# A change to a kernel

A Trainium2 kernel in raw Bass. Each change is traced through the code before it is run; then its result is given, and at the end why.

## The inputs

From the reference program:

~~~python
kernel_name = 'mk_xattn_ffn_d1_seqx_r8_d59c8d'
~~~

The reference program's inputs, by name, type and shape:

~~~text
x: float32 [64, 64, 256]
ctx_1024: float32 [64, 64, 128]
fside_BxSx2_0: float32 [64, 64, 2]
L0_xattn_Wq: float32 [256, 256]
L0_xattn_Wkv: float32 [128, 512]
L0_xattn_Wout: float32 [256, 256]
L0_xattn_bout: float32 [256]
L0_ffn_Wg: float32 [8, 256]
L0_ffn_W1: float32 [8, 176, 256]
L0_ffn_W2: float32 [8, 176, 256]
L0_ffn_W3: float32 [8, 256, 176]
~~~

## The kernel

This version passes the check below. Parts that the changes do not touch are left out, as marked.

~~~python
import math
from contextlib import ExitStack
import numpy as np
import concourse.bass as bass
from concourse import mybir
P = 128
ALU = mybir.AluOpType
ACT = mybir.ActivationFunctionType
F32 = mybir.dt.float32
BF16 = mybir.dt.bfloat16
I32 = mybir.dt.int32
U32 = mybir.dt.uint32
AX_X = mybir.AxisListType.X
MAGIC = 1.5 * 2.0 ** 23
EPS = 1e-5
class Turn:
    def __init__(self, i, c, u=2):
        self.i, self.c, self.u = i, c, u
    def plus(self, d):
        return Turn(self.i, self.c + d, self.u)
    def times(self, m, d=0):
        return self.i * (self.u * m) + (self.c * m + d)
    @property
    def n(self):
        return self.times(1)
    def slot(self, ring):
        return self.c % ring
    def round(self, ring):
        return self.i * (self.u // ring) + self.c // ring
    @property
    def par(self):
        return self.slot(2)
    @property
    def half(self):
        return self.round(2)
    def within(self, end):
        return not isinstance(self.i, int) or 0 <= self.n < end
def xattn_ffn_kernel(nc, x, ctx_in, pos, Wq, Wkv, Wout, bout, Wg, W1, W2, W3, out):
    B, N, D = x.shape
    CD = ctx_in.shape[2]
    E, H, _ = W1.shape
    TOKENS = B * N
    T = TOKENS // P
    KC = D // P
    HEADS, HD = 32, 8
    GH = 8
    G = HEADS // GH
    GW = GH * HD
    SCALE = float(np.float32(1.0) / np.sqrt(np.float32(HD)))
    HA = 96
    HB = H - HA
    OVER = HA - HB
    RC = TOKENS + P
    NBLK = 2 * TOKENS // P + E - 1
    SPARE = E - 1
    RW = D + 1
    NOWHERE = 1 << 20
    assert N == 64 and P == 2 * N and T % 2 == 0 and NBLK % 4 == 3 and CD == P and D == 2 * P
    x_rows = x.rearrange("b n d -> (b n) d")
# ... lines 60 to 62 left out
    routed = nc.dram_tensor("routed_rows", (E * RC + SPARE * P, RW), F32, kind="Internal").ap()
    results = nc.dram_tensor("result_rows", (2 * TOKENS, D), F32, kind="Internal").ap()
    with ExitStack() as es:
        def sb(name, shape, dt=F32):
            return es.enter_context(nc.sbuf_tensor(name, shape, dt))
        def sem(name):
            return es.enter_context(nc.semaphore(name))
        banks = [es.enter_context(nc.psum_tensor(f"bank{n}", [P, 512], F32)) for n in range(8)]
        ps_l, ps_pt, ps_qk, ps_vo, ps_nd, ps_tr = banks[0:2], banks[2:4], banks[4], banks[5], banks[6], banks[7]
        xres = sb("xres", [P, T, D])
        ctx_sb = sb("ctx_sb", [P, 2, CD])
        xn = sb("xn", [P, 2, D])
        stats = sb("stats", [P, 2, 6])
        mv1 = sb("mv1", [P, 2, 2])
        rstd1 = sb("rstd1", [P, 2])
        mv2 = sb("mv2", [P, 2, 2])
        rstd2 = sb("rstd2", [P, 2])
# ... lines 80 to 85 left out
        rot = sb("rot", [P, 512])
        kT = sb("kT", [P, 2, G, N])
        qbd = sb("qbd", [P, 2, G, P])
        km = sb("km", [P, 2, G, GH, N])
        vst = sb("vst", [P, 2, 2 * HEADS // 2, 32])
        rowmax = sb("rowmax", [P, 2, GH])
        shifted = sb("shifted", [P, 2, 512])
# ... lines 93 to 96 left out
        xs = sb("xs", [P, 2, 2, RW])
        x2T = sb("x2T", [P, D])
        top8 = sb("top8", [P, 8])
        idx8 = sb("idx8", [P, 8], U32)
        idxf = sb("idxf", [P, 2])
        onehot = sb("onehot", [P, 2, E])
        chosen = sb("chosen", [P, E], BF16)
        seen = sb("seen", [P, E], BF16)
        place = sb("place", [P, E])
        place2 = sb("place2", [P, 2, E])
        slotf = sb("slotf", [P, 2])
        slots = sb("slots", [P, 2, 2], I32)
        topv = sb("topv", [P, T, 2])
        ident = sb("ident", [P, P])
        tri = sb("tri", [P, P], BF16)
        ones_bf = sb("ones_bf", [P, P], BF16)
# ... lines 113 to 115 left out
        bout_sb = sb("bout_sb", [P, D])
# ... lines 117 to 123 left out
        region = sb("region", [P, E])
# ... lines 125 to 134 left out
        wgT = sb("wgT", [P, KC, E])
# ... lines 136 to 156 left out
        RB = 4
# ... lines 158 to 170 left out
        in_tile = [sem("in_even"), sem("in_odd")]
# ... lines 172 to 179 left out
        stats1_done, mv1_done, rstd1_done, xn_done, xb_done = (
            sem(s) for s in ("stats1_done", "mv1_done", "rstd1_done", "xn_done", "xb_done"))
        eps1_done, eps2_done = sem("eps1_done"), sem("eps2_done")
        xT_done, xT_sb, qk_done, v_done, v_sb = (sem(s) for s in ("xT_done", "xT_sb", "qk_done", "v_done", "v_sb"))
        rope_done, rot_done = sem("rope_done"), sem("rot_done")
        kT_done, kT_sb, qT_done, qT_sb, km_done = (sem(s) for s in ("kT_done", "kT_sb", "qT_done", "qT_sb", "km_done"))
        l_done, max_done, shift_done, exp_done, pt_done, pt_sb, pv_done = (
            sem(s) for s in ("l_done", "max_done", "shift_done", "exp_done", "pt_done", "pt_sb", "pv_done"))
        rden_done, norm_done, out_done, x1_done = (sem(s) for s in ("rden_done", "norm_done", "out_done", "x1_done"))
        stats2_done, mv2_done, rstd2_done, x2n_done = (
            sem(s) for s in ("stats2_done", "mv2_done", "rstd2_done", "x2n_done"))
        x2T_done, x2T_sb, gate_done, top_done, rank_done, rank_read, slot_done = (
            sem(s) for s in ("x2T_done", "x2T_sb", "gate_done", "top_done", "rank_done", "rank_read", "slot_done"))
        route_step = sem("route_step")
        chosen_done = sem("chosen_done")
        scattered = [sem("scattered_even"), sem("scattered_odd")]
# ... lines 196 to 208 left out
        N_POOL_CONST, N_DVE_CONST, N_W = 9, 13, 6
        NWT = E * KC * 2 + E
# ... lines 211 to 234 left out
        def apart(eng):
            eng.sem_inc(waits_over, 1)
        def wait_past(eng, semaphore, value):
            if not (isinstance(value, int) and value <= 0):
                eng.wait_ge(semaphore, value)
        def pipeline(eng, body):
            def do(stage, t, *args):
                if t.within(T):
                    stage(t, *args)
            for c in range(-3, 3):
                body(do, Turn(0, c))
            with eng.Fori(1, (T - 4) // 2) as i:
                body(do, Turn(i, 1))
                body(do, Turn(i, 2))
            for c in range(T - 3, T + 2):
                body(do, Turn(0, c))
        def blocks(eng, body, before, after, prepare=None):
            def do(stage, b):
                if b.within(NBLK):
                    stage(b)
            for c in range(-before, 7):
                body(do, Turn(0, c, 4))
            with eng.Fori(1, (NBLK - 7) // 4) as i:
                if prepare:
                    prepare(i)
                for c in range(3, 7):
                    body(do, Turn(i, c, 4))
            for c in range(NBLK - 4, NBLK + after):
                body(do, Turn(0, c, 4))
        def upto(value):
            return min(value, T) if isinstance(value, int) else value
        @block.sync
        def _(sp):
            def load_tile(t):
                wait_past(sp, xn_done, t.n - 1)
                apart(sp)
                wait_past(sp, xT_done, t.n - 1)
                apart(sp)
                sp.dma_start(xres[:, bass.ds(t.n, 1), :].rearrange("p a d -> p (a d)"),
                             x_rows[bass.ds(t.times(P), P), :]).then_inc(in_tile[t.par], 16)
                sp.dma_start(ctx_sb[:, t.par, :], ctx_rows[bass.ds(t.times(P), P), :]).then_inc(in_tile[t.par], 16)
            load_tile(Turn(0, 0))
            sp.dma_start(wkv_raw[:], Wkv).then_inc(w_in, 16)
# ... lines 278 to 325 left out
        def _(pool):
# ... lines 327 to 355 left out
            def rstd_of_x1(t):
                pool.wait_ge(mv2_done, t.n + 1)
                wait_past(pool, rstd2_done, t.n)
                apart(pool)
                nc.gpsimd.tensor_scalar(var_eps2[:], mv2[:, t.par, 1:2], EPS, None, ALU.add).then_inc(eps2_done, 1)
                pool.wait_ge(eps2_done, t.n + 1)
                wait_past(pool, x2n_done, t.times(3))
                nc.gpsimd.tensor_tensor(rstd2[:, t.par:t.par + 1], var_eps2[:], minus_half[:], ALU.pow)\
                    .then_inc(rstd2_done, 1)
            def add_bias(t):
                pool.wait_ge(w_in, 16 * N_W)
                pool.wait_ge(xn_done, t.n + 1)
                xt = xres[:, bass.ds(t.n, 1), :].rearrange("p a d -> p (a d)")
                nc.gpsimd.tensor_tensor(xt, xt, bout_sb[:], ALU.add).then_inc(xb_done, 1)
            def rotate(t):
                pool.wait_ge(rope_done, t.n + 1)
                wait_past(pool, qT_done, t.n)
                nc.gpsimd.tensor_tensor(rot[:], rope_a[:], rope_b[:], ALU.add).then_inc(rot_done, 1)
            def mask_keys(t):
                pool.wait_ge(kT_sb, t.n + 1)
                wait_past(pool, l_done, t.times(G, -G))
                for g in range(G):
                    nc.gpsimd.tensor_tensor(km[:, t.par, g], kT[:, t.par, g].unsqueeze(1).broadcast_to([P, GH, N]),
                                            mask[:].unsqueeze(2).broadcast_to([P, GH, N]), ALU.mult)\
                        .then_inc(km_done, 1)
            def scatter(t):
                pool.wait_ge(slot_done, t.n + 1)
                apart(pool)
                for k in range(2):
                    nc.gpsimd.indirect_dma_start(
                        routed[:, :], bass.IndirectOffsetOnAxis(ap=slots[:, t.par, k:k + 1], axis=0),
                        xs[:, t.par, k, :], None).then_inc(scattered[t.par], 16)
            pool.wait_ge(dve_const, N_DVE_CONST)
            def body(do, t):
                do(mask_keys, t.plus(1))
                do(scatter, t.plus(-3))
                do(rotate, t.plus(2))
                do(rstd_of_x, t.plus(3))
                do(add_bias, t.plus(2))
                do(rstd_of_x1, t.plus(-1))
            pipeline(pool, body)
            scatter(Turn(0, T - 1))
            def take_dest(b):
                pool.wait_ge(blk_in[b.slot(RB)], b.round(RB) * 16 + 16)
                wait_past(pool, y_out[b.slot(RB)], b.round(RB) * 16)
                apart(pool)
                nc.gpsimd.tensor_copy(blk_dest[:, b.slot(RB):b.slot(RB) + 1], xb[:, b.slot(RB), D:RW])\
                    .then_inc(dest_done, 1)
# ... lines 404 to 414 left out
            def ffn_body(do, b):
                do(take_dest, b)
                do(store_block, b.plus(-2))
            blocks(pool, ffn_body, 0, 2)
        @block.vector
        def _(dve):
            V = nc.vector
            def stats_of_x(t):
                dve.wait_ge(in_tile[t.par], t.half * 32 + 32)
                wait_past(dve, mv1_done, t.n)
                apart(dve)
                V.bn_stats(stats[:, 0, :], xres[:, bass.ds(t.n, 1), :].rearrange("p a d -> p (a d)"))\
                    .then_inc(stats1_done, 1)
                dve.wait_ge(stats1_done, t.n + 1)
                wait_past(dve, xn_done, t.n - 1)
                apart(dve)
                V.bn_aggr(mv1[:, t.par, :], stats[:, 0, :]).then_inc(mv1_done, 1)
            def normalise_x(t):
                dve.wait_ge(rstd1_done, t.n + 1)
                wait_past(dve, xT_done, t.n - 1)
                V.tensor_scalar(xn[:, t.par, :], xres[:, bass.ds(t.n, 1), :].rearrange("p a d -> p (a d)"),
                                mv1[:, t.par, 0:1], rstd1[:, t.par:t.par + 1], ALU.subtract, ALU.mult)\
                    .then_inc(xn_done, 1)
            def rope(t):
                dve.wait_ge(qk_done, t.n + 1)
                wait_past(dve, rot_done, t.n)
                cos = cos_t[:, bass.ds(t.n, 1), :].rearrange("p a c -> p (a c)")
                V.tensor_tensor(rope_a[:].rearrange("p (s c) -> p s c", c=4),
                                ps_qk[:].rearrange("p (s c) -> p s c", c=4),
                                cos.unsqueeze(1).broadcast_to([P, P, 4]), ALU.mult)
                for i in range(2):
                    sn = sin_t[:, bass.ds(t.n, 1), i, :].rearrange("p a c -> p (a c)")
                    o = rope_b[:].rearrange("p (s i h c) -> p s i h c", s=2 * G, i=2, c=4)[:, :, i]
                    q = ps_qk[:].rearrange("p (s i h c) -> p s i h c", s=2 * G, i=2, c=4)[:, :, 1 - i]
                    ins = V.tensor_tensor(o, q, sn.unsqueeze(1).unsqueeze(1).broadcast_to([P, 2 * G, GH, 4]), ALU.mult)
                ins.then_inc(rope_done, 1)
            def shift(t, g):
                l = ps_l[g % 2][:].rearrange("p (h k) -> p h k", k=N)
                dve.wait_ge(l_done, t.times(G, g + 1))
                wait_past(dve, shift_done, t.times(G, g - 1))
                V.tensor_reduce(rowmax[:, g % 2, :], l, AX_X, ALU.max).then_inc(max_done, 1)
                dve.wait_ge(max_done, t.times(G, g + 1))
                wait_past(dve, exp_done, t.times(G, g - 1))
                V.tensor_tensor(shifted[:, g % 2, :].rearrange("p (h k) -> p h k", k=N), l,
                                rowmax[:, g % 2, :].unsqueeze(2).broadcast_to([P, GH, N]), ALU.subtract)\
                    .then_inc(shift_done, 1)
            def normalise_attn(t):
                dve.wait_ge(pv_done, t.times(2, 2))
                wait_past(dve, norm_done, t.n)
                V.reciprocal(rden[:], ps_nd[:, D:2 * D]).then_inc(rden_done, 1)
                dve.wait_ge(rden_done, t.n + 1)
                wait_past(dve, out_done, t.n)
                V.tensor_tensor(attnT[:], ps_nd[:, 0:D], rden[:], ALU.mult).then_inc(norm_done, 1)
            def residual(t):
                xt = xres[:, bass.ds(t.n, 1), :].rearrange("p a d -> p (a d)")
                dve.wait_ge(out_done, t.n + 1)
                dve.wait_ge(xb_done, t.n + 1)
                V.tensor_tensor(xt, ps_vo[:, 0:D], xt, ALU.add).then_inc(x1_done, 1)
                dve.wait_ge(x1_done, t.n + 1)
                wait_past(dve, mv2_done, t.n)
                apart(dve)
                V.bn_stats(stats[:, 1, :], xt).then_inc(stats2_done, 1)
                dve.wait_ge(stats2_done, t.n + 1)
                wait_past(dve, x2n_done, t.times(3))
                apart(dve)
                V.bn_aggr(mv2[:, t.par, :], stats[:, 1, :]).then_inc(mv2_done, 1)
            def normalise_x1(t):
                xt = xres[:, bass.ds(t.n, 1), :].rearrange("p a d -> p (a d)")
                dve.wait_ge(rstd2_done, t.n + 1)
                wait_past(dve, scattered[t.par], t.half * 32)
                wait_past(dve, x2T_done, t.n)
                for k in range(2):
                    V.tensor_scalar(xs[:, t.par, k, 0:D], xt, mv2[:, t.par, 0:1], rstd2[:, t.par:t.par + 1],
                                    ALU.subtract, ALU.mult).then_inc(x2n_done, 1)
                V.tensor_copy(xs[:, t.par, :, D:RW],
                              dest[:, bass.ds(t.n, 1), :].rearrange("p a k -> p (a k)").unsqueeze(2))\
                    .then_inc(x2n_done, 1)
            def choose(t):
                scores = ps_tr[:, 0:E]
                dve.wait_ge(gate_done, t.n + 1)
                wait_past(dve, slot_done, t.n)
                apart(dve)
                V.max(top8[:], scores).then_inc(route_step, 1)
                dve.wait_ge(route_step, t.times(6, 1))
                apart(dve)
                V.max_index(idx8[:], top8[:], scores).then_inc(route_step, 1)
                V.tensor_copy(topv[:, bass.ds(t.n, 1), :].rearrange("p a k -> p (a k)"), top8[:, 0:2])
                dve.wait_ge(route_step, t.times(6, 2))
                V.tensor_copy(idxf[:], idx8[:, 0:2]).then_inc(route_step, 1)
                dve.wait_ge(route_step, t.times(6, 3))
                V.tensor_tensor(onehot[:], iota_e[:].unsqueeze(1).broadcast_to([P, 2, E]),
                                idxf[:].unsqueeze(2).broadcast_to([P, 2, E]), ALU.is_equal).then_inc(route_step, 1)
                dve.wait_ge(route_step, t.times(6, 4))
                wait_past(dve, rank_done, t.n)
                V.tensor_tensor(chosen[:], onehot[:, 0, :], onehot[:, 1, :], ALU.add).then_inc(top_done, 1)
            def allot(t):
                dve.wait_ge(rank_done, t.n + 1)
                wait_past(dve, chosen_done, t.n)
                V.tensor_tensor(place[:], ps_tr[:, E:2 * E], region[:], ALU.add).then_inc(rank_read, 1)
                V.tensor_tensor(seen[:], seen[:], chosen[:], ALU.add).then_inc(chosen_done, 1)
                dve.wait_ge(rank_read, t.n + 1)
                V.tensor_tensor(place2[:], onehot[:], place[:].unsqueeze(1).broadcast_to([P, 2, E]), ALU.mult)\
                    .then_inc(route_step, 1)
                dve.wait_ge(route_step, t.times(6, 5))
                V.tensor_reduce(slotf[:], place2[:], AX_X, ALU.add).then_inc(route_step, 1)
                dve.wait_ge(route_step, t.times(6, 6))
                V.tensor_copy(slots[:, t.par, :], slotf[:]).then_inc(slot_done, 1)
            steps = [0]
            def step(ins):
                steps[0] += 1
                ins.then_inc(dve_step, 1)
                dve.wait_ge(dve_step, steps[0])
# ... lines 527 to 558 left out
            V.tensor_scalar(af, af, 3.1415925, -3.1415925, ALU.min, ALU.max).then_inc(rope_tables, 1)
            dve.wait_ge(rope_tables, 4)
            def body(do, t):
                do(normalise_x1, t.plus(-2))
                do(shift, t, 1)
                do(normalise_attn, t.plus(-1))
                do(shift, t, 2)
                do(stats_of_x, t.plus(3))
                do(rope, t.plus(2))
                do(shift, t, 3)
                do(choose, t.plus(-2))
                do(normalise_x, t.plus(3))
                do(residual, t.plus(-1))
                do(shift, t.plus(1), 0)
                do(allot, t.plus(-2))
            pipeline(dve, body)
            dve.wait_ge(cnt_done, 1)
            tabs = [0]
            def tab(ins):
                tabs[0] += 1
                ins.then_inc(tab_step, 1)
                dve.wait_ge(tab_step, tabs[0])
# ... lines 581 to 619 left out
            def copy_y(b):
                dve.wait_ge(y_done, b.n + 1)
                wait_past(dve, y_out[b.slot(RB)], b.round(RB) * 16)
                V.tensor_copy(y_sb[:, b.slot(RB), :], ps_y[b.par][:, 0:D]).then_inc(y_copied, 1)
# ... lines 624 to 645 left out
        def _(act):
            S = nc.scalar
# ... lines 648 to 658 left out
                                           ps_vo[64 * o:64 * o + 64, D:2 * D].rearrange(
                                               "p (j q d) -> p j q d", q=2, d=HD)[:, :, q], ACT.Copy)
                ins.then_inc(v_sb, 1)
            def copy_kT(t):
                act.wait_ge(kT_done, t.n + 1)
                wait_past(act, km_done, t.times(G, -G))
                for b in range(2):
                    ins = S.activation(kT[64 * b:64 * b + 64, t.par], ps_tr[0:64, :].rearrange(
                        "p (g b k) -> p g b k", g=G, b=2)[:, :, b], ACT.Copy)
                ins.then_inc(kT_sb, 1)
            def copy_qT(t):
                act.wait_ge(qT_done, t.n + 1)
                wait_past(act, l_done, t.times(G, -G))
                for b in range(2):
                    ins = S.activation(qbd[64 * b:64 * b + 64, t.par, :, 64 * b:64 * b + 64], ps_tr[0:64, :].rearrange(
                        "p (g b k) -> p g b k", g=G, b=2)[:, :, b], ACT.Copy)
                ins.then_inc(qT_sb, 1)
            def exponential(t, g):
                act.wait_ge(shift_done, t.times(G, g + 1))
                wait_past(act, pt_done, t.times(G, g - 1))
                S.activation(expd[:, g % 2, :], shifted[:, g % 2, :], ACT.Exp, scale=SCALE).then_inc(exp_done, 1)
            def copy_pT(t, g):
                act.wait_ge(pt_done, t.times(G, g + 1))
                wait_past(act, pv_done, t.times(2, g // 2 - 1))
                S.activation(pT[:, g, :], ps_pt[g % 2][:], ACT.Copy).then_inc(pt_sb, 1)
            def copy_x2T(t):
                act.wait_ge(x2T_done, t.n + 1)
                wait_past(act, gate_done, t.n)
                S.activation(x2T[:], ps_tr[:, 0:D], ACT.Copy).then_inc(x2T_sb, 1)
# ... lines 688 to 695 left out
                .then_inc(wg_sb, 1)
            act.wait_ge(dve_const, N_DVE_CONST)
            def body(do, t):
                do(copy_kT, t.plus(1))
                do(exponential, t, 1)
                do(copy_xT, t.plus(2))
                do(copy_pT, t, 0)
                do(copy_qT, t.plus(1))
                do(exponential, t, 2)
                do(copy_v, t.plus(1))
                do(copy_pT, t, 1)
                do(copy_x2T, t.plus(-2))
                do(exponential, t, 3)
                do(copy_pT, t, 2)
                do(exponential, t.plus(1), 0)
                do(copy_pT, t, 3)
            pipeline(act, body)
            for n in range(0, NWT, 2):
                act.wait_ge(wt_done, n + 1)
# ... lines 715 to 726 left out
            def ffn_body(do, b):
                do(silu, b)
                do(copy_xbT, b.plus(1))
# ... lines 730 to 738 left out
        def _(pe):
            M = nc.tensor
            def transpose_x(t):
                pe.wait_ge(xn_done, t.n + 1)
                pe.wait_ge(in_tile[t.par], t.half * 32 + 32)
                wait_past(pe, kT_sb, t.n)
                for c in range(KC):
                    M.transpose(ps_tr[:, c * P:(c + 1) * P], xn[:, t.par, c * P:(c + 1) * P], ident[:])
                M.transpose(ps_tr[:, D:D + P], ctx_sb[:, t.par, :], ident[:]).then_inc(xT_done, 1)
# ... lines 748 to 759 left out
                        ins = M.matmul(ps_vo[64 * o:64 * o + 64, D + b * P:D + (b + 1) * P],
                                       xT[:, t.par, D + 64 * b:D + 64 * b + 64], wv_p[:, o, :], start=True, stop=True)
                ins.then_inc(v_done, 1)
            def transpose_rot(first, done):
                apart(pe)
                for g in range(G):
                    ins = M.transpose(ps_tr[0:GW, g * P:(g + 1) * P], rot[:, first + g * GW:first + (g + 1) * GW],
                                      ident[:])
                ins.then_inc(done, 1)
            def transpose_k(t):
                pe.wait_ge(rot_done, t.n + 1)
                wait_past(pe, qT_sb, t.n)
                wait_past(pe, rank_read, t.n - 3)
                transpose_rot(D, kT_done)
            def transpose_q(t):
                pe.wait_ge(kT_sb, t.n + 1)
                pe.wait_ge(xT_sb, upto(t.n + 2))
                transpose_rot(0, qT_done)
            def logits(t, g):
                pe.wait_ge(km_done, t.times(G, g + 1))
                if g == 0:
                    pe.wait_ge(qT_sb, t.n + 1)
                wait_past(pe, shift_done, t.times(G, g - 1))
                M.matmul(ps_l[g % 2][:], qbd[:, t.par, g, :], km[:, t.par, g].rearrange("p h k -> p (h k)"),
                         start=True, stop=True).then_inc(l_done, 1)
# ... lines 785 to 808 left out
            def project_out(t):
                pe.wait_ge(norm_done, t.n + 1)
                pe.wait_ge(v_sb, upto(t.n + 3))
                for c in range(KC):
                    ins = M.matmul(ps_vo[:, 0:D], attnT[:, c * P:(c + 1) * P], wout_sb[:, c, :],
                                   start=(c == 0), stop=(c == KC - 1))
                ins.then_inc(out_done, 1)
            def transpose_x1(t):
                pe.wait_ge(x2n_done, t.times(3, 3))
                pe.wait_ge(qT_sb, upto(t.n + 4))
                wait_past(pe, rank_read, t.n)
                for c in range(KC):
                    ins = M.transpose(ps_tr[:, c * P:(c + 1) * P], xs[:, t.par, 0, c * P:(c + 1) * P], ident[:])
                ins.then_inc(x2T_done, 1)
            def score(t):
                pe.wait_ge(x2T_sb, t.n + 1)
                for c in range(KC):
                    ins = M.matmul(ps_tr[:, 0:E], x2T[:, c * P:(c + 1) * P], wgT[:, c, :],
                                   start=(c == 0), stop=(c == KC - 1))
                ins.then_inc(gate_done, 1)
            def rank(t):
                pe.wait_ge(top_done, t.n + 1)
                wait_past(pe, chosen_done, t.n)
                M.matmul(ps_tr[:, E:2 * E], tri[:], chosen[:], start=True, stop=False)
                M.matmul(ps_tr[:, E:2 * E], ones_bf[:], seen[:], start=False, stop=True).then_inc(rank_done, 1)
            pe.wait_ge(pool_const, N_POOL_CONST)
            pe.wait_ge(w_in, 16 * N_W)
            for c in range(KC):
# ... lines 837 to 839 left out
            pe.wait_ge(dve_const, N_DVE_CONST)
            def body(do, t):
                do(logits, t, 2)
                do(transpose_k, t.plus(1))
                do(transpose_p, t, 0)
                do(transpose_x, t.plus(2))
                do(attend, t.plus(-1), 1)
                do(logits, t, 3)
                do(transpose_q, t.plus(1))
                do(transpose_p, t, 1)
                do(project_v, t.plus(1))
                do(project_qk, t.plus(2))
                do(transpose_x1, t.plus(-2))
                do(logits, t.plus(1), 0)
                do(transpose_p, t, 2)
                do(attend, t, 0)
                do(score, t.plus(-2))
                do(project_out, t.plus(-1))
                do(logits, t.plus(1), 1)
                do(transpose_p, t, 3)
                do(rank, t.plus(-2))
            pipeline(pe, body)
            pe.wait_ge(chosen_done, T)
            pe.wait_ge(x1_done, T)
# ... lines 864 to 895 left out
            def load_experts(i):
                pe.load(ahead, exp_i[0:1, bass.ds(i * RB, 2 * RB)])
                experts[:] = [pe.snap(r, min_val=0, max_val=E - 1) for r in ahead]
# ... lines 899 to 936 left out
_INS = ['x', 'ctx_1024', 'fside_BxSx2_0', 'L0_xattn_Wq', 'L0_xattn_Wkv', 'L0_xattn_Wout', 'L0_xattn_bout',
        'L0_ffn_Wg', 'L0_ffn_W1', 'L0_ffn_W2', 'L0_ffn_W3']
def kernel(**inputs):
# ... lines 940 to 945 left out
    for name in _INS:
        a = _np.ascontiguousarray(inputs[name])
        arrays[f"in_{name}_dram"] = a
        args.append(nc.dram_tensor(f"in_{name}_dram", a.shape, _mybir.dt.from_np(a.dtype), kind="ExternalInput").ap())
    args.append(nc.dram_tensor("out_0_dram", (64, 64, 256), _mybir.dt.float32, kind="ExternalOutput").ap())
# ... lines 951 to 954 left out
~~~

## The check

Each version is built for the chip and then run in the instruction-level simulator with its race detector on. The run must end, and the outputs must be finite and agree with the reference within bounds. A version can fail by a data race, a semaphore race, a deadlock, NaN or inf, wrong values, a read of memory that it has not written, or a refusal by the build. The simulator fills memory that was never written with NaN and refuses most reads of bytes that still belong to an earlier tile.

## Change 1, to the kernel above

~~~diff
--- before.py
+++ after.py
@@ -70,6 +70,7 @@
         banks = [es.enter_context(nc.psum_tensor(f"bank{n}", [P, 512], F32)) for n in range(8)]
         ps_l, ps_pt, ps_qk, ps_vo, ps_nd, ps_tr = banks[0:2], banks[2:4], banks[4], banks[5], banks[6], banks[7]
         xres = sb("xres", [P, T, D])
+        x_sb = sb("x_sb", [P, 2, D])
         ctx_sb = sb("ctx_sb", [P, 2, CD])
         xn = sb("xn", [P, 2, D])
         stats = sb("stats", [P, 2, 6])
@@ -98,13 +99,11 @@
         x2T = sb("x2T", [P, D])
         top8 = sb("top8", [P, 8])
         idx8 = sb("idx8", [P, 8], U32)
-        idxf = sb("idxf", [P, 2])
         onehot = sb("onehot", [P, 2, E])
         chosen = sb("chosen", [P, E], BF16)
         seen = sb("seen", [P, E], BF16)
         place = sb("place", [P, E])
         place2 = sb("place2", [P, 2, E])
-        slotf = sb("slotf", [P, 2])
         slots = sb("slots", [P, 2, 2], I32)
         topv = sb("topv", [P, T, 2])
         ident = sb("ident", [P, P])
@@ -182,12 +181,13 @@
         eps1_done, eps2_done = sem("eps1_done"), sem("eps2_done")
         xT_done, xT_sb, qk_done, v_done, v_sb = (sem(s) for s in ("xT_done", "xT_sb", "qk_done", "v_done", "v_sb"))
         rope_done, rot_done = sem("rope_done"), sem("rot_done")
-        kT_done, kT_sb, qT_done, qT_sb, km_done = (sem(s) for s in ("kT_done", "kT_sb", "qT_done", "qT_sb", "km_done"))
+        kqT_done, kT_sb, qT_sb, km_done = (sem(s) for s in ("kqT_done", "kT_sb", "qT_sb", "km_done"))
         l_done, max_done, shift_done, exp_done, pt_done, pt_sb, pv_done = (
             sem(s) for s in ("l_done", "max_done", "shift_done", "exp_done", "pt_done", "pt_sb", "pv_done"))
         rden_done, norm_done, out_done, x1_done = (sem(s) for s in ("rden_done", "norm_done", "out_done", "x1_done"))
         stats2_done, mv2_done, rstd2_done, x2n_done = (
             sem(s) for s in ("stats2_done", "mv2_done", "rstd2_done", "x2n_done"))
+        x2c_done = sem("x2c_done")
         x2T_done, x2T_sb, gate_done, top_done, rank_done, rank_read, slot_done = (
             sem(s) for s in ("x2T_done", "x2T_sb", "gate_done", "top_done", "rank_done", "rank_read", "slot_done"))
         route_step = sem("route_step")
@@ -241,12 +241,12 @@
             def do(stage, t, *args):
                 if t.within(T):
                     stage(t, *args)
-            for c in range(-3, 3):
+            for c in range(-4, 5):
                 body(do, Turn(0, c))
-            with eng.Fori(1, (T - 4) // 2) as i:
+            with eng.Fori(2, (T - 6) // 2) as i:
                 body(do, Turn(i, 1))
                 body(do, Turn(i, 2))
-            for c in range(T - 3, T + 2):
+            for c in range(T - 5, T + 3):
                 body(do, Turn(0, c))
         def blocks(eng, body, before, after, prepare=None):
             def do(stage, b):
@@ -266,12 +266,11 @@
         @block.sync
         def _(sp):
             def load_tile(t):
-                wait_past(sp, xn_done, t.n - 1)
+                wait_past(sp, xb_done, t.n - 1)
                 apart(sp)
                 wait_past(sp, xT_done, t.n - 1)
                 apart(sp)
-                sp.dma_start(xres[:, bass.ds(t.n, 1), :].rearrange("p a d -> p (a d)"),
-                             x_rows[bass.ds(t.times(P), P), :]).then_inc(in_tile[t.par], 16)
+                sp.dma_start(x_sb[:, t.par, :], x_rows[bass.ds(t.times(P), P), :]).then_inc(in_tile[t.par], 16)
                 sp.dma_start(ctx_sb[:, t.par, :], ctx_rows[bass.ds(t.times(P), P), :]).then_inc(in_tile[t.par], 16)
             load_tile(Turn(0, 0))
             sp.dma_start(wkv_raw[:], Wkv).then_inc(w_in, 16)
@@ -359,27 +358,33 @@
                 apart(pool)
                 nc.gpsimd.tensor_scalar(var_eps2[:], mv2[:, t.par, 1:2], EPS, None, ALU.add).then_inc(eps2_done, 1)
                 pool.wait_ge(eps2_done, t.n + 1)
-                wait_past(pool, x2n_done, t.times(3))
+                wait_past(pool, x2n_done, t.times(2))
                 nc.gpsimd.tensor_tensor(rstd2[:, t.par:t.par + 1], var_eps2[:], minus_half[:], ALU.pow)\
                     .then_inc(rstd2_done, 1)
+            def normalise_x(t):
+                pool.wait_ge(rstd1_done, t.n + 1)
+                wait_past(pool, xT_done, t.n - 1)
+                apart(pool)
+                nc.gpsimd.tensor_scalar(xn[:, t.par, :], x_sb[:, t.par, :], mv1[:, t.par, 0:1],
+                                        rstd1[:, t.par:t.par + 1], ALU.subtract, ALU.mult).then_inc(xn_done, 1)
             def add_bias(t):
                 pool.wait_ge(w_in, 16 * N_W)
-                pool.wait_ge(xn_done, t.n + 1)
-                xt = xres[:, bass.ds(t.n, 1), :].rearrange("p a d -> p (a d)")
-                nc.gpsimd.tensor_tensor(xt, xt, bout_sb[:], ALU.add).then_inc(xb_done, 1)
+                nc.gpsimd.tensor_tensor(xres[:, bass.ds(t.n, 1), :].rearrange("p a d -> p (a d)"),
+                                        x_sb[:, t.par, :], bout_sb[:], ALU.add).then_inc(xb_done, 1)
             def rotate(t):
                 pool.wait_ge(rope_done, t.n + 1)
-                wait_past(pool, qT_done, t.n)
+                wait_past(pool, kqT_done, t.n)
                 nc.gpsimd.tensor_tensor(rot[:], rope_a[:], rope_b[:], ALU.add).then_inc(rot_done, 1)
-            def mask_keys(t):
+            def mask_keys(t, first):
                 pool.wait_ge(kT_sb, t.n + 1)
                 wait_past(pool, l_done, t.times(G, -G))
-                for g in range(G):
+                for g in range(first, first + 2):
                     nc.gpsimd.tensor_tensor(km[:, t.par, g], kT[:, t.par, g].unsqueeze(1).broadcast_to([P, GH, N]),
                                             mask[:].unsqueeze(2).broadcast_to([P, GH, N]), ALU.mult)\
                         .then_inc(km_done, 1)
             def scatter(t):
                 pool.wait_ge(slot_done, t.n + 1)
+                pool.wait_ge(x2c_done, t.n + 1)
                 apart(pool)
                 for k in range(2):
                     nc.gpsimd.indirect_dma_start(
@@ -387,14 +392,15 @@
                         xs[:, t.par, k, :], None).then_inc(scattered[t.par], 16)
             pool.wait_ge(dve_const, N_DVE_CONST)
             def body(do, t):
-                do(mask_keys, t.plus(1))
+                do(mask_keys, t.plus(1), 0)
+                do(rstd_of_x1, t.plus(-2))
+                do(mask_keys, t.plus(1), 2)
+                do(rotate, t.plus(2))
+                do(rstd_of_x, t.plus(4))
+                do(normalise_x, t.plus(4))
+                do(add_bias, t.plus(4))
                 do(scatter, t.plus(-3))
-                do(rotate, t.plus(2))
-                do(rstd_of_x, t.plus(3))
-                do(add_bias, t.plus(2))
-                do(rstd_of_x1, t.plus(-1))
             pipeline(pool, body)
-            scatter(Turn(0, T - 1))
             def take_dest(b):
                 pool.wait_ge(blk_in[b.slot(RB)], b.round(RB) * 16 + 16)
                 wait_past(pool, y_out[b.slot(RB)], b.round(RB) * 16)
@@ -423,18 +429,12 @@
                 dve.wait_ge(in_tile[t.par], t.half * 32 + 32)
                 wait_past(dve, mv1_done, t.n)
                 apart(dve)
-                V.bn_stats(stats[:, 0, :], xres[:, bass.ds(t.n, 1), :].rearrange("p a d -> p (a d)"))\
-                    .then_inc(stats1_done, 1)
+                V.bn_stats(stats[:, 0, :], x_sb[:, t.par, :]).then_inc(stats1_done, 1)
+            def mean_of_x(t):
                 dve.wait_ge(stats1_done, t.n + 1)
                 wait_past(dve, xn_done, t.n - 1)
                 apart(dve)
                 V.bn_aggr(mv1[:, t.par, :], stats[:, 0, :]).then_inc(mv1_done, 1)
-            def normalise_x(t):
-                dve.wait_ge(rstd1_done, t.n + 1)
-                wait_past(dve, xT_done, t.n - 1)
-                V.tensor_scalar(xn[:, t.par, :], xres[:, bass.ds(t.n, 1), :].rearrange("p a d -> p (a d)"),
-                                mv1[:, t.par, 0:1], rstd1[:, t.par:t.par + 1], ALU.subtract, ALU.mult)\
-                    .then_inc(xn_done, 1)
             def rope(t):
                 dve.wait_ge(qk_done, t.n + 1)
                 wait_past(dve, rot_done, t.n)
@@ -448,77 +448,82 @@
                     q = ps_qk[:].rearrange("p (s i h c) -> p s i h c", s=2 * G, i=2, c=4)[:, :, 1 - i]
                     ins = V.tensor_tensor(o, q, sn.unsqueeze(1).unsqueeze(1).broadcast_to([P, 2 * G, GH, 4]), ALU.mult)
                 ins.then_inc(rope_done, 1)
-            def shift(t, g):
-                l = ps_l[g % 2][:].rearrange("p (h k) -> p h k", k=N)
+            def grouped_logits(g):
+                return ps_l[g % 2][:].rearrange("p (h k) -> p h k", k=N)
+            def peak(t, g):
                 dve.wait_ge(l_done, t.times(G, g + 1))
                 wait_past(dve, shift_done, t.times(G, g - 1))
-                V.tensor_reduce(rowmax[:, g % 2, :], l, AX_X, ALU.max).then_inc(max_done, 1)
+                V.tensor_reduce(rowmax[:, g % 2, :], grouped_logits(g), AX_X, ALU.max).then_inc(max_done, 1)
+            def shift(t, g):
                 dve.wait_ge(max_done, t.times(G, g + 1))
                 wait_past(dve, exp_done, t.times(G, g - 1))
-                V.tensor_tensor(shifted[:, g % 2, :].rearrange("p (h k) -> p h k", k=N), l,
+                V.tensor_tensor(shifted[:, g % 2, :].rearrange("p (h k) -> p h k", k=N), grouped_logits(g),
                                 rowmax[:, g % 2, :].unsqueeze(2).broadcast_to([P, GH, N]), ALU.subtract)\
                     .then_inc(shift_done, 1)
-            def normalise_attn(t):
+            def invert_sums(t):
                 dve.wait_ge(pv_done, t.times(2, 2))
                 wait_past(dve, norm_done, t.n)
                 V.reciprocal(rden[:], ps_nd[:, D:2 * D]).then_inc(rden_done, 1)
+            def normalise_attn(t):
                 dve.wait_ge(rden_done, t.n + 1)
                 wait_past(dve, out_done, t.n)
                 V.tensor_tensor(attnT[:], ps_nd[:, 0:D], rden[:], ALU.mult).then_inc(norm_done, 1)
+            def row(t):
+                return xres[:, bass.ds(t.n, 1), :].rearrange("p a d -> p (a d)")
             def residual(t):
-                xt = xres[:, bass.ds(t.n, 1), :].rearrange("p a d -> p (a d)")
                 dve.wait_ge(out_done, t.n + 1)
                 dve.wait_ge(xb_done, t.n + 1)
-                V.tensor_tensor(xt, ps_vo[:, 0:D], xt, ALU.add).then_inc(x1_done, 1)
+                V.tensor_tensor(row(t), ps_vo[:, 0:D], row(t), ALU.add).then_inc(x1_done, 1)
+            def stats_of_x1(t):
                 dve.wait_ge(x1_done, t.n + 1)
                 wait_past(dve, mv2_done, t.n)
                 apart(dve)
-                V.bn_stats(stats[:, 1, :], xt).then_inc(stats2_done, 1)
+                V.bn_stats(stats[:, 1, :], row(t)).then_inc(stats2_done, 1)
+            def mean_of_x1(t):
                 dve.wait_ge(stats2_done, t.n + 1)
-                wait_past(dve, x2n_done, t.times(3))
+                wait_past(dve, x2n_done, t.times(2))
                 apart(dve)
                 V.bn_aggr(mv2[:, t.par, :], stats[:, 1, :]).then_inc(mv2_done, 1)
             def normalise_x1(t):
-                xt = xres[:, bass.ds(t.n, 1), :].rearrange("p a d -> p (a d)")
                 dve.wait_ge(rstd2_done, t.n + 1)
                 wait_past(dve, scattered[t.par], t.half * 32)
                 wait_past(dve, x2T_done, t.n)
-                for k in range(2):
-                    V.tensor_scalar(xs[:, t.par, k, 0:D], xt, mv2[:, t.par, 0:1], rstd2[:, t.par:t.par + 1],
-                                    ALU.subtract, ALU.mult).then_inc(x2n_done, 1)
+                V.tensor_scalar(xs[:, t.par, 0, 0:D], row(t), mv2[:, t.par, 0:1], rstd2[:, t.par:t.par + 1],
+                                ALU.subtract, ALU.mult).then_inc(x2n_done, 1)
                 V.tensor_copy(xs[:, t.par, :, D:RW],
                               dest[:, bass.ds(t.n, 1), :].rearrange("p a k -> p (a k)").unsqueeze(2))\
                     .then_inc(x2n_done, 1)
-            def choose(t):
-                scores = ps_tr[:, 0:E]
+            def best_scores(t):
                 dve.wait_ge(gate_done, t.n + 1)
                 wait_past(dve, slot_done, t.n)
                 apart(dve)
-                V.max(top8[:], scores).then_inc(route_step, 1)
-                dve.wait_ge(route_step, t.times(6, 1))
+                V.max(top8[:], ps_vo[:, 0:E]).then_inc(route_step, 1)
+            def best_experts(t):
+                dve.wait_ge(route_step, t.times(4, 1))
                 apart(dve)
-                V.max_index(idx8[:], top8[:], scores).then_inc(route_step, 1)
+                V.max_index(idx8[:], top8[:], ps_vo[:, 0:E]).then_inc(route_step, 1)
                 V.tensor_copy(topv[:, bass.ds(t.n, 1), :].rearrange("p a k -> p (a k)"), top8[:, 0:2])
-                dve.wait_ge(route_step, t.times(6, 2))
-                V.tensor_copy(idxf[:], idx8[:, 0:2]).then_inc(route_step, 1)
-                dve.wait_ge(route_step, t.times(6, 3))
+            def mark_choices(t):
+                dve.wait_ge(route_step, t.times(4, 2))
                 V.tensor_tensor(onehot[:], iota_e[:].unsqueeze(1).broadcast_to([P, 2, E]),
-                                idxf[:].unsqueeze(2).broadcast_to([P, 2, E]), ALU.is_equal).then_inc(route_step, 1)
-                dve.wait_ge(route_step, t.times(6, 4))
+                                idx8[:, 0:2].unsqueeze(2).broadcast_to([P, 2, E]), ALU.is_equal).then_inc(route_step, 1)
+            def join_choices(t):
+                dve.wait_ge(route_step, t.times(4, 3))
                 wait_past(dve, rank_done, t.n)
                 V.tensor_tensor(chosen[:], onehot[:, 0, :], onehot[:, 1, :], ALU.add).then_inc(top_done, 1)
-            def allot(t):
+            def place_tokens(t):
                 dve.wait_ge(rank_done, t.n + 1)
                 wait_past(dve, chosen_done, t.n)
-                V.tensor_tensor(place[:], ps_tr[:, E:2 * E], region[:], ALU.add).then_inc(rank_read, 1)
+                V.tensor_tensor(place[:], ps_vo[:, E:2 * E], region[:], ALU.add).then_inc(rank_read, 1)
                 V.tensor_tensor(seen[:], seen[:], chosen[:], ALU.add).then_inc(chosen_done, 1)
+            def select_places(t):
                 dve.wait_ge(rank_read, t.n + 1)
                 V.tensor_tensor(place2[:], onehot[:], place[:].unsqueeze(1).broadcast_to([P, 2, E]), ALU.mult)\
                     .then_inc(route_step, 1)
-                dve.wait_ge(route_step, t.times(6, 5))
-                V.tensor_reduce(slotf[:], place2[:], AX_X, ALU.add).then_inc(route_step, 1)
-                dve.wait_ge(route_step, t.times(6, 6))
-                V.tensor_copy(slots[:, t.par, :], slotf[:]).then_inc(slot_done, 1)
+            def set_slots(t):
+                dve.wait_ge(route_step, t.times(4, 4))
+                with nc.allow_low_precision(reason="sums of one row number and zeros"):
+                    V.tensor_reduce(slots[:, t.par, :], place2[:], AX_X, ALU.add).then_inc(slot_done, 1)
             steps = [0]
             def step(ins):
                 steps[0] += 1
@@ -559,18 +564,30 @@
             V.tensor_scalar(af, af, 3.1415925, -3.1415925, ALU.min, ALU.max).then_inc(rope_tables, 1)
             dve.wait_ge(rope_tables, 4)
             def body(do, t):
+                do(peak, t, 1)
+                do(residual, t.plus(-2))
+                do(shift, t, 1)
+                do(stats_of_x1, t.plus(-2))
+                do(rope, t.plus(2))
+                do(mean_of_x1, t.plus(-2))
+                do(peak, t, 2)
+                do(shift, t, 2)
+                do(invert_sums, t.plus(-1))
                 do(normalise_x1, t.plus(-2))
-                do(shift, t, 1)
                 do(normalise_attn, t.plus(-1))
-                do(shift, t, 2)
-                do(stats_of_x, t.plus(3))
-                do(rope, t.plus(2))
+                do(peak, t, 3)
+                do(best_scores, t.plus(-3))
                 do(shift, t, 3)
-                do(choose, t.plus(-2))
-                do(normalise_x, t.plus(3))
-                do(residual, t.plus(-1))
+                do(best_experts, t.plus(-3))
+                do(stats_of_x, t.plus(4))
+                do(mark_choices, t.plus(-3))
+                do(mean_of_x, t.plus(4))
+                do(join_choices, t.plus(-3))
+                do(peak, t.plus(1), 0)
+                do(place_tokens, t.plus(-3))
                 do(shift, t.plus(1), 0)
-                do(allot, t.plus(-2))
+                do(select_places, t.plus(-3))
+                do(set_slots, t.plus(-3))
             pipeline(dve, body)
             dve.wait_ge(cnt_done, 1)
             tabs = [0]
@@ -659,19 +676,24 @@
                                            ps_vo[64 * o:64 * o + 64, D:2 * D].rearrange(
                                                "p (j q d) -> p j q d", q=2, d=HD)[:, :, q], ACT.Copy)
                 ins.then_inc(v_sb, 1)
+            def transposed_halves(first):
+                for o in range(2):
+                    for b in range(2):
+                        yield o, b, ps_tr[64 * o:64 * o + 64, first:first + D].rearrange(
+                            "p (g b k) -> p g b k", g=G // 2, b=2)[:, :, b]
             def copy_kT(t):
-                act.wait_ge(kT_done, t.n + 1)
+                act.wait_ge(kqT_done, t.n + 1)
                 wait_past(act, km_done, t.times(G, -G))
-                for b in range(2):
-                    ins = S.activation(kT[64 * b:64 * b + 64, t.par], ps_tr[0:64, :].rearrange(
-                        "p (g b k) -> p g b k", g=G, b=2)[:, :, b], ACT.Copy)
+                for o, b, ps in transposed_halves(0):
+                    ins = S.activation(kT[64 * b:64 * b + 64, t.par].rearrange("p (g o) k -> p g o k", o=2)[:, :, o],
+                                       ps, ACT.Copy)
                 ins.then_inc(kT_sb, 1)
             def copy_qT(t):
-                act.wait_ge(qT_done, t.n + 1)
+                act.wait_ge(kqT_done, t.n + 1)
                 wait_past(act, l_done, t.times(G, -G))
-                for b in range(2):
-                    ins = S.activation(qbd[64 * b:64 * b + 64, t.par, :, 64 * b:64 * b + 64], ps_tr[0:64, :].rearrange(
-                        "p (g b k) -> p g b k", g=G, b=2)[:, :, b], ACT.Copy)
+                for o, b, ps in transposed_halves(D):
+                    ins = S.activation(qbd[64 * b:64 * b + 64, t.par, :, 64 * b:64 * b + 64].rearrange(
+                        "p (g o) k -> p g o k", o=2)[:, :, o], ps, ACT.Copy)
                 ins.then_inc(qT_sb, 1)
             def exponential(t, g):
                 act.wait_ge(shift_done, t.times(G, g + 1))
@@ -681,6 +703,10 @@
                 act.wait_ge(pt_done, t.times(G, g + 1))
                 wait_past(act, pv_done, t.times(2, g // 2 - 1))
                 S.activation(pT[:, g, :], ps_pt[g % 2][:], ACT.Copy).then_inc(pt_sb, 1)
+            def copy_x1n(t):
+                act.wait_ge(x2n_done, t.times(2, 1))
+                wait_past(act, scattered[t.par], t.half * 32)
+                S.activation(xs[:, t.par, 1, 0:D], xs[:, t.par, 0, 0:D], ACT.Copy).then_inc(x2c_done, 1)
             def copy_x2T(t):
                 act.wait_ge(x2T_done, t.n + 1)
                 wait_past(act, gate_done, t.n)
@@ -696,19 +722,20 @@
                 .then_inc(wg_sb, 1)
             act.wait_ge(dve_const, N_DVE_CONST)
             def body(do, t):
+                do(copy_pT, t, 0)
                 do(copy_kT, t.plus(1))
+                do(copy_qT, t.plus(1))
                 do(exponential, t, 1)
-                do(copy_xT, t.plus(2))
-                do(copy_pT, t, 0)
-                do(copy_qT, t.plus(1))
-                do(exponential, t, 2)
                 do(copy_v, t.plus(1))
                 do(copy_pT, t, 1)
+                do(exponential, t, 2)
+                do(copy_xT, t.plus(3))
+                do(copy_pT, t, 2)
+                do(copy_x1n, t.plus(-2))
+                do(exponential, t, 3)
                 do(copy_x2T, t.plus(-2))
-                do(exponential, t, 3)
-                do(copy_pT, t, 2)
+                do(copy_pT, t, 3)
                 do(exponential, t.plus(1), 0)
-                do(copy_pT, t, 3)
             pipeline(act, body)
             for n in range(0, NWT, 2):
                 act.wait_ge(wt_done, n + 1)
@@ -741,7 +768,7 @@
             def transpose_x(t):
                 pe.wait_ge(xn_done, t.n + 1)
                 pe.wait_ge(in_tile[t.par], t.half * 32 + 32)
-                wait_past(pe, kT_sb, t.n)
+                wait_past(pe, qT_sb, t.n - 1)
                 for c in range(KC):
                     M.transpose(ps_tr[:, c * P:(c + 1) * P], xn[:, t.par, c * P:(c + 1) * P], ident[:])
                 M.transpose(ps_tr[:, D:D + P], ctx_sb[:, t.par, :], ident[:]).then_inc(xT_done, 1)
@@ -760,21 +787,15 @@
                         ins = M.matmul(ps_vo[64 * o:64 * o + 64, D + b * P:D + (b + 1) * P],
                                        xT[:, t.par, D + 64 * b:D + 64 * b + 64], wv_p[:, o, :], start=True, stop=True)
                 ins.then_inc(v_done, 1)
-            def transpose_rot(first, done):
-                apart(pe)
-                for g in range(G):
-                    ins = M.transpose(ps_tr[0:GW, g * P:(g + 1) * P], rot[:, first + g * GW:first + (g + 1) * GW],
-                                      ident[:])
-                ins.then_inc(done, 1)
-            def transpose_k(t):
+            def transpose_kq(t):
                 pe.wait_ge(rot_done, t.n + 1)
-                wait_past(pe, qT_sb, t.n)
-                wait_past(pe, rank_read, t.n - 3)
-                transpose_rot(D, kT_done)
-            def transpose_q(t):
-                pe.wait_ge(kT_sb, t.n + 1)
                 pe.wait_ge(xT_sb, upto(t.n + 2))
-                transpose_rot(0, qT_done)
+                wait_past(pe, x2T_sb, t.n - 3)
+                for first, into in ((D, 0), (0, D)):
+                    for c in range(KC):
+                        ins = M.transpose(ps_tr[:, into + c * P:into + (c + 1) * P],
+                                          rot[:, first + c * P:first + (c + 1) * P], ident[:])
+                ins.then_inc(kqT_done, 1)
             def logits(t, g):
                 pe.wait_ge(km_done, t.times(G, g + 1))
                 if g == 0:
@@ -809,28 +830,32 @@
             def project_out(t):
                 pe.wait_ge(norm_done, t.n + 1)
                 pe.wait_ge(v_sb, upto(t.n + 3))
+                wait_past(pe, rank_read, t.n - 1)
                 for c in range(KC):
                     ins = M.matmul(ps_vo[:, 0:D], attnT[:, c * P:(c + 1) * P], wout_sb[:, c, :],
                                    start=(c == 0), stop=(c == KC - 1))
                 ins.then_inc(out_done, 1)
             def transpose_x1(t):
-                pe.wait_ge(x2n_done, t.times(3, 3))
+                pe.wait_ge(x2n_done, t.times(2, 1))
                 pe.wait_ge(qT_sb, upto(t.n + 4))
-                wait_past(pe, rank_read, t.n)
+                pe.wait_ge(xT_sb, upto(t.n + 6))
                 for c in range(KC):
                     ins = M.transpose(ps_tr[:, c * P:(c + 1) * P], xs[:, t.par, 0, c * P:(c + 1) * P], ident[:])
                 ins.then_inc(x2T_done, 1)
             def score(t):
                 pe.wait_ge(x2T_sb, t.n + 1)
+                pe.wait_ge(x1_done, upto(t.n + 2))
+                pe.wait_ge(v_sb, upto(t.n + 5))
+                wait_past(pe, rank_read, t.n)
                 for c in range(KC):
-                    ins = M.matmul(ps_tr[:, 0:E], x2T[:, c * P:(c + 1) * P], wgT[:, c, :],
+                    ins = M.matmul(ps_vo[:, 0:E], x2T[:, c * P:(c + 1) * P], wgT[:, c, :],
                                    start=(c == 0), stop=(c == KC - 1))
                 ins.then_inc(gate_done, 1)
             def rank(t):
                 pe.wait_ge(top_done, t.n + 1)
                 wait_past(pe, chosen_done, t.n)
-                M.matmul(ps_tr[:, E:2 * E], tri[:], chosen[:], start=True, stop=False)
-                M.matmul(ps_tr[:, E:2 * E], ones_bf[:], seen[:], start=False, stop=True).then_inc(rank_done, 1)
+                M.matmul(ps_vo[:, E:2 * E], tri[:], chosen[:], start=True, stop=False)
+                M.matmul(ps_vo[:, E:2 * E], ones_bf[:], seen[:], start=False, stop=True).then_inc(rank_done, 1)
             pe.wait_ge(pool_const, N_POOL_CONST)
             pe.wait_ge(w_in, 16 * N_W)
             for c in range(KC):
@@ -840,24 +865,23 @@
             pe.wait_ge(dve_const, N_DVE_CONST)
             def body(do, t):
                 do(logits, t, 2)
-                do(transpose_k, t.plus(1))
                 do(transpose_p, t, 0)
-                do(transpose_x, t.plus(2))
+                do(transpose_kq, t.plus(1))
                 do(attend, t.plus(-1), 1)
                 do(logits, t, 3)
-                do(transpose_q, t.plus(1))
+                do(project_v, t.plus(1))
                 do(transpose_p, t, 1)
-                do(project_v, t.plus(1))
-                do(project_qk, t.plus(2))
-                do(transpose_x1, t.plus(-2))
+                do(transpose_x, t.plus(3))
+                do(score, t.plus(-3))
                 do(logits, t.plus(1), 0)
                 do(transpose_p, t, 2)
                 do(attend, t, 0)
-                do(score, t.plus(-2))
-                do(project_out, t.plus(-1))
+                do(transpose_x1, t.plus(-2))
+                do(rank, t.plus(-3))
                 do(logits, t.plus(1), 1)
                 do(transpose_p, t, 3)
-                do(rank, t.plus(-2))
+                do(project_qk, t.plus(3))
+                do(project_out, t.plus(-1))
             pipeline(pe, body)
             pe.wait_ge(chosen_done, T)
             pe.wait_ge(x1_done, T)
~~~

### Trace

1. Hunks in order.
- New buffer `x_sb` [P,2,D]; `idxf`, `slotf` removed.
- `kT_done`, `qT_done` merge into `kqT_done`; new `x2c_done`.
- `pipeline`: prologue -4..4, `Fori(2,(T-6)//2)`, epilogue T-5..T+2.
- `load_tile`: DMA into `x_sb[:, t.par]`; waits on `xb_done` in place of `xn_done`.
- Pool: gains `normalise_x`; `add_bias` reads `x_sb`, writes `xres`, loses `wait_ge(xn_done, t.n+1)`; `mask_keys` split in two; `scatter` waits on `x2c_done`; new order; trailing `scatter` removed.
- DVE: stages split; `x2n_done` 2 per tile, `route_step` 4 per tile; scores and ranks read from `ps_vo`; `is_equal` on U32 `idx8`; reduce into I32 `slots`.
- ACT: `copy_kT`/`copy_qT` read 64-partition halves of `ps_tr`; new `copy_x1n`; new order.
- PE: `transpose_kq` fills all 512 columns of `ps_tr`; `score`, `rank` write `ps_vo`; new waits and order.

2. Loop range. The output is (64,64,256), so TOKENS=4096, T=32. Prologue covers t=-4..4. The loop has i=2..12, so t=2i+1, 2i+2 runs 5..26. The epilogue covers 27..34. Offsets -3..+4 give tiles 2..30 inside the loop, all valid. Tile 0 at offset +4 is reached at t=-4, and tile 31 at offset -3 at t=34, so the removed `scatter(T-1)` is covered. In the loop, the largest `upto` argument is `t.n+6` for tile 24 (=30) and `t.n+5` for tile 23 (=28), both at most 32.

3. Who writes `x_sb`, who reads it? The SP DMA writes it and increments `in_tile[t.par]` by 16. There are three readers: DVE `bn_stats` (waits `in_tile >= half*32+32`), Pool `normalise_x`, Pool `add_bias`. `normalise_x(n)` waits `rstd1_done >= n+1`. `rstd_of_x` is left out; its printed twin `rstd_of_x1` waits on `mv2_done`, but the link from `mv1_done` to `rstd1_done` is not printed. The parent's `normalise_x` read `mv1` behind that same wait, so `rstd1_done` has to follow `mv1_done`, which follows `stats1_done` and `in_tile`. `add_bias(n)` has no wait of its own on the tile, but it stands after that wait on Pool's queue, so its read of `x_sb` follows the load. Its write to `xres[:, n]` is the first, and `residual` waits `xb_done >= n+1` before reading it.

4. Refill of the slot. `load_tile(n)` overwrites the slot of tile n-2. It waits `xb_done >= n-1` and `xT_done >= n-1`.
- `add_bias(n-2)`: its increment makes `xb_done` n-1. Ordered.
- `normalise_x(n-2)`: `transpose_x(n-2)` waits `xn_done >= n-1` before incrementing `xT_done` to n-1. Ordered.
- `bn_stats(n-2)`: precedes `mv1_done`, `rstd1_done`, `xn_done`, `xT_done`. Ordered.
For n=2: waits `xb_done>=1`, `xT_done>=1`. Pool's `add_bias(0)` runs at t=-4 and PE's `transpose_x(0)` at t=-3; neither needs tile 2. The SP calls of `load_tile` after tile 0 are left out.

5. `ps_tr` (bank 7), PE order at turn t: `transpose_kq(t+1)`, `transpose_x(t+3)`, `transpose_x1(t-2)`.
- `transpose_kq(n)`, n=t+1: `xT_sb >= n+2` covers `copy_xT(t+2)`; `x2T_sb >= n-3` = t-2 covers `copy_x2T(t-3)`. `qT_sb(n-1)` is covered by the previous turn's `transpose_x`.
- `transpose_x(t+3)`: `qT_sb >= t+2` covers `copy_qT(t+1)`. `copy_kT(t+1)` precedes it on ACT with no wait on `kT_sb` here. Does PE see `kT_sb` elsewhere? The Trainium skill, "PSUM — Partial Sum Buffer", states that the ScalarE queue is strict FIFO; both are reads by one in-order engine, so the increment on the later copy follows the earlier read.
- `transpose_x1(t-2)`: `xT_sb >= t+4` covers `copy_xT(t+3)`, `qT_sb >= t+2` as above.
At the end `transpose_kq(31)` waits `upto(33)`=32 and `x2T_sb>=28`, both reachable.

6. Layout of k and q. GW=64, so chunk c holds group 2c on partitions 0..63 and group 2c+1 on 64..127; columns are c*128 + b*64 + k. `transposed_halves` takes partitions 64·o and splits columns as (g=2, b=2, k=64). The destination `(g o)` index is 2g+o, which equals 2c+o. Shapes [64,2,64] on both sides. k comes from `rot[D:]` into column 0 and q from `rot[0:]` into column D, matching `transposed_halves(0)` and `(D)`. The parent already copied partitions 0..63 to 64..127; the move 64→0 is new, with starts on quadrant boundaries.

7. `ps_vo` (bank 5), PE order: `project_v(t+1)`, `score(t-3)`, `rank(t-3)`, `project_out(t-1)`.
- `score(t-3)`: `x1_done >= t-1` covers `residual(t-2)`, `v_sb >= t+2` covers `copy_v(t+1)`. Closed.
- `rank(t-3)`: `top_done` follows `max` and `max_index` through `route_step` 1..3. Its `start=True` clears bits only after `score`'s group is finished.
- `project_out(t-1)`: `rank_read >= t-2` covers `place_tokens(t-3)`.
- `project_v(t+1)` writes columns D..2D, after `project_out(t-2)` of the previous turn. DVE's `residual(t-2)` reads `ps_vo[:, 0:D]` at the start of DVE turn t. The same skill page states that two engines in one bank and quadrant collide even at disjoint columns, so an order is needed.

8. What orders `residual(t-2)` before `project_v(t+1)`? The waits of `project_v` are left out, and the diff has no hunk for them. The printed path: PE issues `logits(t,3)` just before, which waits `shift_done >= 4t+2`, that is `shift(t,1)`. DVE's order is `peak(t,1)`, `residual(t-2)`, `shift(t,1)`, so the increment comes from an instruction after `residual` on the in-order DVE queue. For t=5: `shift_done >= 22`, reached by `shift(5,1)` after `residual(3)`. Prologue t=-1 (`project_v(0)`): no residual exists. Last `project_v(31)` at t=30: `logits(30,3)` exists. That wait closes it. `copy_v(t+1)` follows `v_done`, so ACT and DVE do not share the bank either.

9. Counts. `x2n_done`: two per tile; value 2n+1 is the `tensor_scalar`, which is what `transpose_x1` and `copy_x1n` read. `route_step`: `max`, `max_index`, `is_equal`, `place2` give 4n+1..4n+4, matching the waits. `scatter(n)` reads column D written by the second increment; `slot_done(n)` comes later on DVE. `km_done`: 2+2 in order g=0..3. `copy_x1n` writes `xs[...,1,0:D]` while DVE writes column D: disjoint bytes.

10. Any cycle? PE `transpose_x1(t-2)` needs DVE `normalise_x1(t-2)`, after `invert_sums(t-1)`, which needs `attend(t-1,1)`, earlier on PE. `rank(t-3)` needs `join_choices`, after `stats_of_x(t+4)`, which needs load t+4, hence `add_bias(t+2)` and `transpose_x(t+2)`, both from earlier turns. Pool `rstd_of_x1(t-2)` needs `mean_of_x1(t-2)`, after `rope(t+2)`, which waits `rot_done >= t+2` from Pool's previous turn. Pool `scatter(t-3)` ends the turn after `set_slots(t-3)`. `transpose_x(t+3)` needs `normalise_x(t+3)` from Pool turn t-1. `score(t-3)` needs `copy_v(t+1)`, after `copy_pT(t,0)`, `exponential(t,1)`, all fed earlier. No cycle appears.

11. New operands. `x_sb` adds 2 KiB per partition; the total cannot be formed. `is_equal` on U32 indices below E converts exactly. The reduce into I32 sums one row number and zeros, and carries `allow_low_precision`. Pool's `tensor_scalar` with two fp32 pointer scalars touches SBUF only; the Trainium skill does not say whether the build accepts mixed dtypes in `is_equal`.

12. Forecast. No fault follows from the printed lines. The riskiest new access is `project_v(t+1)` writing bank 5 beside `residual(t-2)`, closed by `wait_past(pe, shift_done, t.times(G, g - 1))` in `logits(t,3)`. Remaining risk lies in orders that rest on queue position and in the new dtypes. The version is expected to pass.

Verdict before the run: it passes the check (chance of passing: 62 in 100).

### Result

The version passed the check.

## Why change 1 passed

A near version failed with a data race:

~~~text
PsumBankConflict: PSUM bank conflict (core 0): PE WRITE(bank5) and the earlier DVE READ(bank5) both use PSUM bank 5, partitions 0-31, and nothing orders them: the earlier instruction is DVE instruction #942 and engine PE is only synchronized with DVE instructions through #941.
Prior Instruction I-2446 : DVE TensorTensor wait:S[chosen_done]>=30 out=[dt.float32@place_set:[[8, 128], [1, 8]]] in=[dt.float32@bank5_set+8:[[512, 128], [1, 8]], dt.float32@region_set:[[8, 128], [1, 8]]] op=AluOpType.add  update:S[rank_read]++1
[cut]
~~~

From that version to this one:

~~~diff
--- before.py
+++ after.py
@@ -847,4 +847,5 @@
                 pe.wait_ge(x1_done, upto(t.n + 2))
                 pe.wait_ge(v_sb, upto(t.n + 5))
+                wait_past(pe, rank_read, t.n)
                 for c in range(KC):
                     ins = M.matmul(ps_vo[:, 0:E], x2T[:, c * P:(c + 1) * P], wgT[:, c, :],
~~~

The tightest spot is `ps_vo` (bank 5) at the pipeline's tail. `score(n)` writes `ps_vo[:, 0:E]`, and `place_tokens(n-1)` reads `ps_vo[:, E:2 * E]`. The Trainium skill, "PSUM — Partial Sum Buffer", states that two engines on one bank and quadrant collide even at disjoint columns, and the message applies the same rule.

For n up to 30, `project_out(n+1)` runs on PE one turn earlier and waits `rank_read >= n`, which already orders the pair. At turn 33, `project_out(32)` is skipped by `t.within(T)`. For `score(31)` only its own `wait_past(pe, rank_read, t.n)`, value 31, orders it after `place_tokens(30)`.

The near version lacks that line. Its prior instruction waits `chosen_done>=30`, reads `bank5_set+8` and `region`, and increments `rank_read`: this is `place_tokens(30)`, DVE #942. PE was synchronized through #941, likely `join_choices(30)`, whose `top_done` `rank(30)` awaits. The shown message does not name the PE write; it is `score(31)`: `score` is the only stage that the diff touches, and in PE's printed order `score(31)` is the next write to bank 5 after `rank(30)`.

In the kernel before the change, these accesses were on `ps_tr`, guarded by the same wait in `transpose_x1`, ahead of `score`. The change moved it into `score`. On a chip: not run.

The trace in hindsight. The pass was forecast without the deciding line. Step 7 called `score` "Closed" on `x1_done` and `v_sb`, never cited its `rank_read` wait, and did not run turns 33 and 34. Step 12 therefore named `project_v` against `residual` as riskiest; that check in step 8 recounts (22 at t=5).

Step 5, "`qT_sb(n-1)` is covered by the previous turn's `transpose_x`", is false for n=31: `transpose_x(32)` is skipped, and the cover is `qT_sb >= 31` in `logits(30, 0)` and `transpose_x1(27)`.

Step 3 rested on the left-out `rstd_of_x`, step 4 on unprinted `load_tile` calls. The result settles that the build accepts the U32 `is_equal` and the I32 reduce.

To carry over. When a change moves stages into a shared PSUM bank of a software pipeline, list every earlier reader of that bank for each PE write and run the last turns by hand. An order borrowed from a neighbouring stage's wait disappears once that stage is skipped at the tail.
